# Global attention gated by a six-layer local-window transformer, with residual

A Trainium2 kernel in raw Bass, and a series of changes to it. Each change is traced through the code, then its result is given.

The kernel runs in stages. It normalises and projects the input, computes 16 heads of full attention, projects their output, runs six local-attention layers with gated feed-forward, and finally gates and adds the residual. In the attention stage each head's negated row maximum is split into nmax_hi and nmax_lo, passed through max_scratch in DRAM, and loaded as two extra rows of qs before the exponentials. The layer stage pipelines 96 tiles of 128 tokens over the engines with lags of -1 to 4 steps; kT keeps 32 carried key columns ahead of the 128 new ones, and vtile is a ring of four slots from which the sync queue's DMAs fill the window buffer vwin. Each engine has its own instruction stream, and hand-placed semaphore counts order the shared buffers, in many places also between instructions of one engine.

## The inputs

The reference program's inputs, by name, type and shape:

~~~text
L0_attn_x: float32 [1, 2048, 128]
L0_attn_Wv: float32 [128, 128]
L0_attn_Wk: float32 [128, 128]
L0_attn_Wq: float32 [128, 128]
L0_attn_Wo: float32 [128, 128]
L0_attn_bo: float32 [128]
L0_ffn_Wqkv: float32 [6, 128, 3072]
L0_ffn_q_scale: float32 [6, 64]
L0_ffn_k_scale: float32 [6, 64]
L0_ffn_Wo: float32 [6, 1024, 128]
L0_ffn_ln_g: float32 [6, 128]
L0_ffn_ln_b: float32 [6, 128]
L0_ffn_W1: float32 [6, 128, 682]
L0_ffn_b1: float32 [6, 682]
L0_ffn_W2: float32 [6, 341, 128]
L0_ffn_b2: float32 [6, 128]
~~~

## The kernel

This version passes the check below. Parts that the changes do not touch are left out, as marked.

~~~python
from contextlib import ExitStack
import numpy as np
import concourse.bass as bass
from concourse import mybir
F32 = mybir.dt.float32
F32R = mybir.dt.float32r
BF16 = mybir.dt.bfloat16
ALU = mybir.AluOpType
ACT = mybir.ActivationFunctionType
AX = mybir.AxisListType
P = 128
SEQ = 2048
DIM = 128
TILES = SEQ // P
BANK = 512
GH = 16
GD = DIM // GH
SPLIT = 4 * GD
GBUF = 4
LEAD = 20
PSLOTS = 8
PVB = 2
VCOL = 32
DEPTH = 6
NH = 16
HD = 64
PAIRS = NH // 2
WIN = 32
NWIN = P // WIN
KEYS = 2 * WIN
INNER = NH * HD
FF = int(DIM * 4 * 2 / 3)
FFT = 3
FFL = FF - (FFT - 1) * P
STEPS = DEPTH * TILES
EPS = 1e-5
LAST = 4
def need(eng, sem, value):
    if not isinstance(value, int) or value > 0:
        eng.wait_ge(sem, value)
def layer_of(n):
    l = n // TILES if isinstance(n, int) else (n >> 4)
    return l if isinstance(n, int) else l.with_bounds(min_val=0, max_val=DEPTH - 1)
def build(nc, x, wv, wk, wq, wo, bo, lqkv, lqs, lks, lwo, lg, lb, lw1, lb1, lw2, lb2,
          rope, carry_scale, mask, eye, out):
    scratch = nc.dram_tensor("split_operands", [4, DIM, SEQ], F32, kind="Internal").ap()
    max_scratch = nc.dram_tensor("maxima", [2, TILES, P], F32, kind="Internal").ap()
    persistent = ExitStack()
    def keep(name, shape, dt=F32):
        return persistent.enter_context(nc.sbuf_tensor(name, shape, dt))
    with persistent:
        ident = keep("ident", [P, P])
        X = keep("X", [P, 1 + SEQ])
        att = keep("att", [P, SEQ])
        with ExitStack() as ctx:
            vtok = ctx.enter_context(nc.sbuf_tensor("vtok", [P, TILES, DIM], F32))
            otok = ctx.enter_context(nc.sbuf_tensor("otok", [P, TILES, DIM], F32))
            wout = ctx.enter_context(nc.sbuf_tensor("wout", [P, DIM], F32))
            bout = ctx.enter_context(nc.sbuf_tensor("bout", [P, 1], F32))
# ... lines 60 to 64 left out
def stage_a(nc, x, wq, wk, wv, wo, bo, eye, scratch, ident, X, vtok, wout, bout):
    with ExitStack() as ctx:
        def sb(name, shape, dt=F32):
            return ctx.enter_context(nc.sbuf_tensor(name, shape, dt))
        def sem(name):
            return ctx.enter_context(nc.semaphore(name))
# ... lines 71 to 76 left out
        w = sb("w_in", [P, 3, DIM])
        split = sb("split", [P, 4, SEQ], F32R)
        ps = ctx.enter_context(nc.psum_tensor("psA", [P, 8, BANK], F32))
        x_in, w_in, cst_in, stored = sem("x_in"), sem("w_in_s"), sem("cst_in"), sem("stored")
        v_sum, v_mean, v_xc, v_var, v_rstd, v_xn = (sem(f"v_{n}") for n in ("sum", "mean", "xc", "var", "rstd", "xn"))
        a_sq, p_xt, a_xt, p_qk, v_hi, v_lo, p_v, a_v = (
            sem(n) for n in ("a_sq", "p_xt", "a_xt", "p_qk", "v_hi", "v_lo", "p_v", "a_v"))
        g_zero, a_std = sem("g_zero"), sem("a_std")
        block = ctx.enter_context(nc.Block())
        @block.sync
        def _(sp):
            sp.dma_start(xin[:], x[0].rearrange("(t p) d -> p t d", p=P)).then_inc(x_in, 16)
            sp.dma_start(ident[:], eye).then_inc(cst_in, 16)
            for n, src in enumerate((wq, wk, wv)):
                sp.dma_start(w[:, n, :], src).then_inc(w_in, 16)
            sp.dma_start(wout[:], wo).then_inc(cst_in, 16)
            sp.dma_start(bout[:], bo.rearrange("(d a) -> d a", a=1)).then_inc(cst_in, 16)
            for n in range(4):
                sp.wait_ge(v_hi if n % 2 == 0 else v_lo, 4 * (n // 2 + 1))
                sp.dma_start(scratch[n], split[:, n, :].bitcast(F32)).then_inc(stored, 16)
            sp.wait_ge(stored, 64)
        @block.gpsimd
        def _(pool):
            pool.memset(X[:, 0:1], 0.0).then_inc(g_zero, 1)
        @block.vector
        def _(dve):
# ... lines 103 to 118 left out
            for m in range(8):
                n, c = m // 4, m % 4
                dve.wait_ge(p_qk, m + 1)
                hi, lo = split[:, 2 * n, c * BANK:(c + 1) * BANK], split[:, 2 * n + 1, c * BANK:(c + 1) * BANK]
                dve.tensor_copy(hi, ps[:, m, :]).then_inc(v_hi, 1)
                dve.wait_ge(v_hi, m + 1)
                dve.tensor_tensor(lo, ps[:, m, :], hi.bitcast(F32), ALU.subtract).then_inc(v_lo, 1)
        @block.scalar
        def _(act):
            act.wait_ge(v_xc, 1)
            act.activation(sq[:], xc[:], ACT.Square).then_inc(a_sq, 1)
            act.wait_ge(v_rstd, 1)
            act.activation(std[:], rstd[:], ACT.Sqrt).then_inc(a_std, 1)
            for c in range(4):
                act.wait_ge(p_xt, c + 1)
                act.activation(X[:, 1 + c * BANK:1 + (c + 1) * BANK], ps[:, c, :], ACT.Copy).then_inc(a_xt, 1)
            for c in range(4):
                act.wait_ge(p_v, c + 1)
                act.activation(vtok[:, 4 * c:4 * c + 4, :], ps[:, c, :].rearrange("p (t d) -> p t d", t=4),
                               ACT.Copy).then_inc(a_v, 1)
        @block.tensor
        def _(pe):
# ... lines 141 to 148 left out
            for m in range(8):
                n, c = m // 4, m % 4
                pe.matmul(ps[:, m, :], w[:, n, :], X[:, 1 + c * BANK:1 + (c + 1) * BANK],
                          start=True, stop=True).then_inc(p_qk, 1)
            for t in range(TILES):
                if t % 4 == 0:
                    pe.wait_ge(v_lo, t // 4 + 1)
                last = pe.matmul(ps[:, t // 4, t % 4 * P:(t % 4 + 1) * P], X[:, 1 + t * P:1 + (t + 1) * P],
                                 w[:, 2, :], start=True, stop=True)
                if t % 4 == 3:
                    last.then_inc(p_v, 1)
def stage_b(nc, scratch, max_scratch, ident, vtok, otok):
    WARM = 8
    TOTAL = GH * TILES
    with ExitStack() as ctx:
        def sb(name, shape, dt=F32):
            return ctx.enter_context(nc.sbuf_tensor(name, shape, dt))
        def pb(name, shape):
            return ctx.enter_context(nc.psum_tensor(name, shape, F32))
        def sem(name):
            return ctx.enter_context(nc.semaphore(name))
# ... lines 170 to 184 left out
        loaded = [sem(f"loaded{b}") for b in range(GBUF)]
        max_out, max_rows = sem("max_out"), sem("max_rows")
        g_init, v_init, g_vs = sem("g_init"), sem("v_init"), sem("g_vs")
        p_max, v_red, v_nmax, p_maxt, v_mhi, v_mlo = (
            sem(n) for n in ("p_max", "v_red", "v_nmax", "p_maxt", "v_mhi", "v_mlo"))
        p_exp, a_exp, p_pv, a_oacc, p_ot, v_rden, v_otok = (
            sem(n) for n in ("p_exp", "a_exp", "p_pv", "a_oacc", "p_otr", "v_rdenB", "v_otok"))
        LOADS = 9
        block = ctx.enter_context(nc.Block())
        def walk(eng, step):
            for w in range(WARM):
                step(w, w, 0)
            with eng.Fori(0, 3) as g:
                for k in range(WARM, WARM + 4 * TILES):
                    step(g * (4 * TILES) + k, k, g)
            for w in range(WARM + 12 * TILES, TOTAL):
                step(w, w, 0)
        @block.sync
        def _(sp):
            def load(h, b):
                rows = bass.ds(h * GD, GD)
                for r, (qn, kn) in enumerate(((0, 2), (0, 3), (1, 2), (1, 3))):
                    sp.dma_start(qs[r * GD:(r + 1) * GD, b, :].bitcast(F32), scratch[qn, rows, :]).then_inc(loaded[b], 16)
                    sp.dma_start(ks[r * GD:(r + 1) * GD, b, :].bitcast(F32), scratch[kn, rows, :]).then_inc(loaded[b], 16)
                sp.dma_start(qs[SPLIT:SPLIT + 2, b, :].bitcast(F32), zero2[:].bitcast(F32)).then_inc(loaded[b], 16)
            def put_max(h, b):
                sp.wait_ge(v_mlo, h + 1)
                for r, src in ((0, nmax_hi), (1, nmax_lo)):
                    sp.dma_start(max_scratch[r], src[:].bitcast(F32)).then_inc(max_out, 16)
                sp.wait_ge(max_out, h * 32 + 32)
                sp.dma_start(qs[SPLIT:SPLIT + 2, b, :].bitcast(F32),
                             max_scratch.rearrange("r t q -> r (t q)")).then_inc(max_rows, 16)
            sp.wait_ge(g_init, 3)
            sp.wait_ge(v_init, 4)
            for h in range(GBUF):
                load(h, h)
            put_max(0, 0)
            def head(h, k):
                put_max(h, k % GBUF)
                sp.wait_ge(p_exp, 2 * TILES * h)
                sp.wait_ge(p_pv, (TILES // PVB) * (h - 1) + 1) if k > 1 else None
                load(h + GBUF - 1, (k - 1) % GBUF)
            with sp.Fori(0, 3) as g:
                for k in range(1, 5):
                    head(g * 4 + k, k)
            for h in range(13, GH):
                put_max(h, h % GBUF)
            sp.wait_ge(max_rows, 16 * GH)
        @block.gpsimd
        def _(pool):
            pool.memset(zero2[:].bitcast(F32), 0.0).then_inc(g_init, 1)
            pool.memset(vs[:], 0.0).then_inc(g_init, 1)
            pool.wait_ge(g_init, 2)
            pool.memset(vs[:, :, :, GD:GD + 1], 1.0).then_inc(g_init, 1)
            pool.wait_ge(g_init, 3)
            def values(h, b):
                pool.tensor_copy(vs[:, b, :, 0:GD], vtok[:, :, bass.ds(h * GD, GD)]).then_inc(g_vs, 1)
            values(0, 0)
            values(1, 1)
            with pool.Fori(1, GH // 2) as hh:
                for b in range(2):
                    pool.wait_ge(p_pv, (TILES // PVB) * (hh * 2 + b - 1))
                    values(hh * 2 + b, b)
        @block.vector
        def _(dve):
            for b in range(GBUF):
                dve.memset(qs[:, b, :].bitcast(F32), 0.0)
                dve.memset(ks[:, b, :].bitcast(F32), 0.0).then_inc(v_init, 1)
            dve.wait_ge(v_init, 4)
            dve.memset(ks[SPLIT:SPLIT + 2, :, :].bitcast(F32), 1.0).then_inc(v_init, 1)
            def reduce_tile(u, ku):
                t, b = ku % TILES, ku // TILES % 2
                for c in range(4):
                    dve.wait_ge(p_max, u * 4 + c + 1)
                    dve.tensor_reduce(part[:, b, t, c:c + 1], ps_max[:, c % 2, :], AX.X, ALU.max).then_inc(v_red, 1)
                if t == TILES - 1:
                    dve.wait_ge(v_red, u * 4 + 4)
                    if ku >= TILES:
                        dve.wait_ge(p_maxt, (u - (TILES - 1)) // TILES)
                    dve.tensor_reduce(nmax[:], part[:, b], AX.X, ALU.max, negate=True).then_inc(v_nmax, 1)
            def split_max(h, first):
                dve.wait_ge(p_maxt, h + 1)
                if not first:
                    dve.wait_ge(max_rows, h * 16)
                dve.tensor_copy(nmax_hi[:], ps_misc[0:TILES, 0:P]).then_inc(v_mhi, 1)
                dve.wait_ge(v_mhi, h + 1)
                dve.tensor_tensor(nmax_lo[:], ps_misc[0:TILES, 0:P], nmax_hi[:].bitcast(F32),
                                  ALU.subtract).then_inc(v_mlo, 1)
            def finish_head(h):
                dve.wait_ge(p_ot, h + 1)
                o = ps_misc[:].rearrange("p (s c m) -> p c s m", s=4, c=4)
                dve.reciprocal(rden[:], o[:, :, :, GD]).then_inc(v_rden, 1)
                dve.wait_ge(v_rden, h + 1)
                dve.tensor_tensor(otok[:, :, bass.ds(h * GD, GD)].rearrange("p (c s) d -> p c s d", c=4),
                                  o[:, :, :, 0:GD], rden[:].unsqueeze(3).broadcast_to([P, 4, 4, GD]),
                                  ALU.mult).then_inc(v_otok, 1)
            for u in range(LEAD):
                reduce_tile(u, u)
                if u == TILES + 1:
                    split_max(0, True)
            def step(w, k, lead):
                if not (isinstance(w, int) and w + LEAD >= TOTAL):
                    reduce_tile(w + LEAD, k + LEAD)
                if k % TILES == 1 and k > 1:
                    finish_head(lead * 4 + (k // TILES - 1))
                if k % TILES == 13 and k < TOTAL - TILES:
                    split_max(lead * 4 + (k // TILES + 1), False)
            walk(dve, step)
            finish_head(GH - 1)
        @block.scalar
        def _(act):
            def step(w, k, lead):
                for half in range(2):
                    act.wait_ge(p_exp, w * 2 + half + 1)
                    if k >= PSLOTS:
                        act.wait_ge(p_pv, lead * (4 * TILES // PVB) + (k // PVB - PSLOTS // PVB + 1))
                    act.activation(prob[:, k % PSLOTS, half * 2 * BANK:(half + 1) * 2 * BANK],
                                   ps_exp[:, half, :], ACT.Exp, scale=GD ** -0.5).then_inc(a_exp, 1)
                if k % TILES == 0 and k > 0:
                    save_o(lead * 4 + (k // TILES - 1), k > TILES)
            def save_o(h, later):
                act.wait_ge(p_pv, (h + 1) * (TILES // PVB))
                if later:
                    act.wait_ge(p_ot, h)
                act.activation(oacc[:], ps_o[:], ACT.Copy).then_inc(a_oacc, 1)
            walk(act, step)
            save_o(GH - 1, True)
        @block.tensor
        def _(pe):
            pe.wait_ge(v_init, 5)
            def max_scores(u, ku, c):
                b, t, n = ku // TILES % GBUF, ku % TILES, u * 4 + c
                if t == 0 and c == 0:
                    pe.wait_ge(loaded[b], ((u - ku % (GBUF * TILES)) // (GBUF * TILES) + 1) * (LOADS * 16))
                if ku > 0 or c >= 2:
                    pe.wait_ge(v_red, n - 1)
                pe.matmul(ps_max[:, c % 2, :], qs[:, b, t * P:(t + 1) * P], ks[:, b, c * BANK:(c + 1) * BANK],
                          start=True, stop=True).then_inc(p_max, 1)
            def turn_max(h, first):
                pe.wait_ge(v_nmax, h + 1)
                if not first:
                    pe.wait_ge(v_otok, h - 1) if not isinstance(h, int) or h > 1 else None
                pe.transpose(ps_misc[0:TILES, 0:P], nmax[:], ident[:]).then_inc(p_maxt, 1)
            def turn_o(h):
                pe.wait_ge(a_oacc, h + 1)
                if isinstance(h, int) and h + 2 > GH:
                    pe.wait_ge(v_otok, h)
                else:
                    pe.wait_ge(v_mlo, h + 2)
                for s in range(4):
                    last = pe.transpose(ps_misc[:, s * P:(s + 1) * P], oacc[:, s * P:(s + 1) * P], ident[:])
                last.then_inc(p_ot, 1)
            def exp_scores(w, k, half):
                b, t = k // TILES % GBUF, k % TILES
                if t == 0 and half == 0:
                    pe.wait_ge(max_rows, (w // TILES + 1) * 16)
                if k > 0:
                    pe.wait_ge(a_exp, w * 2 + half - 1)
                for cc in range(2):
                    last = pe.matmul(ps_exp[:, half, cc * BANK:(cc + 1) * BANK], ks[:, b, t * P:(t + 1) * P],
                                     qs[:, b, (2 * half + cc) * BANK:(2 * half + cc + 1) * BANK],
                                     start=True, stop=True)
                last.then_inc(p_exp, 1)
            def value_products(w, k):
# ... lines 349 to 355 left out
                for m in range(PVB):
                    t = (kk + m) % TILES
                    for c in range(4):
                        last = pe.matmul(ps_o[32 * c:32 * c + VCOL, :], vs[:, h % 2, t, :],
                                         prob[:, (kk + m) % PSLOTS, c * BANK:(c + 1) * BANK],
                                         start=(t == 0), stop=(t == TILES - 1), skip_group_check=True)
                last.then_inc(p_pv, 1)
            for u in range(LEAD):
                for c in range(4):
                    max_scores(u, u, c)
                if u == TILES + 1:
                    turn_max(0, True)
            def step(w, k, lead):
                ahead = not (isinstance(w, int) and w + LEAD >= TOTAL)
                for half in range(2):
                    exp_scores(w, k, half)
# ... lines 372 to 383 left out
def stage_c(nc, ident, otok, wout, bout, att):
    with ExitStack() as ctx:
        def sem(name):
            return ctx.enter_context(nc.semaphore(name))
        ot = ctx.enter_context(nc.sbuf_tensor("ot", [P, SEQ], F32))
        ps = ctx.enter_context(nc.psum_tensor("psC", [P, 8, BANK], F32))
# ... lines 390 to 392 left out
        def _(pe):
            for t in range(TILES):
                last = pe.transpose(ps[:, t // 4, t % 4 * P:(t % 4 + 1) * P], otok[:, t, :], ident[:])
                if t % 4 == 3:
                    last.then_inc(p_t, 1)
            for c in range(4):
                pe.wait_ge(a_t, c + 1)
                pe.matmul(ps[:, 4 + c, :], wout[:], ot[:, c * BANK:(c + 1) * BANK],
                          start=True, stop=True).then_inc(p_w, 1)
        @block.scalar
        def _(act):
            for c in range(4):
                act.wait_ge(p_t, c + 1)
                act.activation(ot[:, c * BANK:(c + 1) * BANK], ps[:, c, :], ACT.Copy).then_inc(a_t, 1)
        @block.vector
        def _(dve):
            for c in range(4):
                dve.wait_ge(p_w, c + 1)
                dve.tensor_scalar(att[:, c * BANK:(c + 1) * BANK], ps[:, 4 + c, :], bout[:, 0:1], None,
                                  ALU.add).then_inc(v_w, 1)
            dve.wait_ge(v_w, 4)
def stage_d(nc, lqkv, lqs, lks, lwo, lg, lb, lw1, lb1, lw2, lb2, rope, carry_scale, mask, ident, X):
    with ExitStack() as ctx:
        def sb(name, shape, dt=F32):
            return ctx.enter_context(nc.sbuf_tensor(name, shape, dt))
        def sem(name):
            return ctx.enter_context(nc.semaphore(name))
# ... lines 420 to 435 left out
        Y = sb("Y", [P, 1 + SEQ])
# ... lines 437 to 447 left out
        kT = sb("kT", [P, PAIRS, 2, WIN + P])
        vtile = sb("vtile", [P, 4, INNER])
        vwin = sb("vwin", [P, NWIN, 2, PAIRS, HD])
        mx = sb("mx", [P, NH])
# ... lines 452 to 466 left out
        big = [ctx.enter_context(nc.psum_tensor(f"big{n}", [P, 2 * BANK], F32)) for n in range(3)]
        small = [ctx.enter_context(nc.psum_tensor(f"small{n}", [P, BANK], F32)) for n in range(2)]
        par, cst = sem("par"), sem("cst")
        w_qkv, w_o, w_ff, vmoved = sem("w_qkv"), sem("w_o"), sem("w_ff"), sem("vmoved")
        g_memset, v_memset, v_cst = sem("g_memset"), sem("v_memset"), sem("v_cst")
        (p_tq, p_tk, p_ot, p_q, p_mu, p_k, p_wo, p_v, p_var, p_pt, p_gate, p_a, p_s, p_pv, p_w2) = (
            sem(f"p_{n}") for n in ("tq", "tk", "otD", "q", "mu", "k", "wo", "vD", "var", "pt", "gate", "a", "s",
                                    "pvD", "w2"))
        (a_carry, a_qT, a_kT, a_oT, a_sqq, a_sqk, a_v, a_norm, a_std, a_pT, a_gelu, a_exp) = (
            sem(f"a_{n}") for n in ("carry", "qT", "kT", "oT", "sqq", "sqk", "vD", "norm", "stdD", "pT", "gelu", "expD"))
        (v_q, v_yc, v_ysq, v_ssq, v_k, v_ssk, v_clamp, v_rk, v_y, v_rstd, v_yn0, v_yn, v_hid, v_max, v_sub,
# ... lines 478 to 483 left out
        NPAR, NQKV, NO, NFF, NVM = 15 * DEPTH, 5, 2, 5, 10
        def pipeline(eng, step):
            for i in range(LAST):
                step(i)
            with eng.Fori(LAST, STEPS) as i:
                step(i)
            for i in range(STEPS, STEPS + LAST):
                step(i)
        def on_tile(i, lag):
            n = i - lag
            return None if isinstance(n, int) and not 0 <= n < STEPS else n
        def upto(value):
            return min(value, STEPS) if isinstance(value, int) else value
        @block.sync
        def _(sp):
            def load_qkv(l):
                sp.wait_ge(v_memset, 4)
                for part in range(2):
                    src = lqkv[l, :, part * INNER:(part + 1) * INNER].rearrange("f (s p d) -> f s p d", s=2, d=HD)
                    dst = wqkv[:, part * INNER:(part + 1) * INNER].rearrange("f (p s d) -> f s p d", s=2, d=HD)
                    for s in range(2):
                        sp.dma_start(dst[:, s], src[:, s]).then_inc(w_qkv, 16)
                sp.dma_start(wqkv[:, 2 * INNER:], lqkv[l, :, 2 * INNER:]).then_inc(w_qkv, 16)
            def load_o(l):
                sp.wait_ge(v_memset, 4)
                src = lwo[l].rearrange("(s p d) n -> s d p n", s=2, d=HD)
                for s in range(2):
                    sp.dma_start(wo_sb[s * HD:(s + 1) * HD], src[s]).then_inc(w_o, 16)
            def load_ff(l):
                sp.wait_ge(v_memset, 4)
                for a in range(2):
                    sp.dma_start(w1_sb[:, a, 0:FF], lw1[l, :, a * FF:(a + 1) * FF]).then_inc(w_ff, 16)
                for j in range(FFT):
                    rows = P if j < FFT - 1 else FFL
                    sp.dma_start(w2_sb[0:rows, j, :], lw2[l, j * P:j * P + rows, :]).then_inc(w_ff, 16)
            def move_v(n, r, first=False):
                if first:
                    sp.wait_ge(a_v, n + 1)
                else:
                    sp.wait_ge(p_pv, n)
                sp.wait_ge(g_memset, 2)
                old = (r + 3) & 3
                cur, prev = vtile[:, r:r + 1, :], vtile[:, old:old + 1, :]
                for s in range(2):
                    half = slice(s * PAIRS * HD, (s + 1) * PAIRS * HD)
                    row = s * KEYS
                    dst = vwin[:].rearrange("p c s q d -> p c s (q d)")
                    sp.dma_start(dst[row:row + WIN, 0:1, s, :], prev[P - WIN:P, :, half]).then_inc(vmoved, 16)
                    sp.dma_start(dst[row + WIN:row + KEYS, 0:1, s, :], cur[0:WIN, :, half]).then_inc(vmoved, 16)
                    for c in range(1, NWIN):
                        sp.dma_start(dst[row:row + KEYS, c:c + 1, s, :],
                                     cur[WIN * (c - 1):WIN * (c + 1), :, half]).then_inc(vmoved, 16)
            load_qkv(0)
            load_o(0)
            load_ff(0)
            move_v(0, 0, first=True)
            for t in (1, 2):
                move_v(t, t)
            with sp.Fori(0, 3) as g:
                for t in range(3, 7):
                    move_v(g * 4 + t, t & 3)
            with sp.Fori(1, DEPTH) as l:
                sp.wait_ge(p_v, l * TILES)
                load_qkv(l)
                for t in range(-1, 2):
                    move_v(l * TILES + t, t & 3)
                sp.wait_ge(p_wo, l * TILES)
                load_o(l)
                move_v(l * TILES + 2, 2)
                sp.wait_ge(p_w2, l * TILES)
                load_ff(l)
                with sp.Fori(0, 3) as g:
                    for t in range(3, 7):
                        move_v(l * TILES + g * 4 + t, t & 3)
            move_v(STEPS - 1, 3)
            sp.wait_ge(vmoved, NVM * 16 * STEPS)
        @block.gpsimd
        def _(pool):
            pool.dma_start(rope_sb[:], rope).then_inc(cst, 16)
            pool.dma_start(cscale[:], carry_scale).then_inc(cst, 16)
            pool.dma_start(mask_f[:], mask).then_inc(cst, 16)
            pool.memset(vwin[:], 0.0).then_inc(g_memset, 1)
            pool.memset(vtile[:, 3, :], 0.0).then_inc(g_memset, 1)
            pool.memset(Y[:, 0:1], 0.0).then_inc(g_memset, 1)
            pool.wait_ge(cst, 48)
            pool.wait_ge(par, NPAR * 16)
            pool.wait_ge(v_memset, 4)
            def shift(dst, src, t, before, done, n):
                at = t * P
                pool.tensor_copy(dst[0:P // 2, :], src[0:P // 2, bass.ds(at + 1, P)])
                for s_before, value in before:
                    need(pool, s_before, value)
                pool.tensor_copy(dst[P // 2:P, :], src[P // 2:P, bass.ds(at, P)]).then_inc(done, 1)
                pool.wait_ge(done, n + 1)
            def prepare(n, before):
                t, l = n & (TILES - 1), layer_of(n)
                need(pool, p_v, n)
                shift(xs, X, t, before, g_xs, n)
                need(pool, v_k, n)
                src = rope_sb[:, bass.ds(t, 1), :, :].rearrange("p o k d -> p (o k) d")
                fac = scales[:, bass.ds(l, 1), :, :].rearrange("p o k d -> p (o k) d")
                pool.tensor_tensor(tab[:], src, fac, ALU.mult).then_inc(g_tab, 1)
            def step(i):
# ... lines 587 to 600 left out
                if (n := on_tile(i, -1)) is not None:
                    prepare(n, [(g_mulk, n)])
            prepare(0, [(g_memset, 3)])
            for i in range(LAST):
                step(i)
            with pool.Fori(LAST, STEPS - 1) as i:
                step(i)
            for i in range(STEPS - 1, STEPS + LAST):
                step(i)
        @block.vector
        def _(dve):
# ... lines 612 to 620 left out
            dve.wait_ge(par, NPAR * 16)
            dve.wait_ge(g_memset, 3)
            def rotate(part, ps):
                x3 = ps[:].rearrange("p (h d) -> p h d", d=HD)
                r1 = rot[:, part].rearrange("p (h d) -> p h d", d=HD)
                r2 = rot2[:, part].rearrange("p (h d) -> p h d", d=HD)
                half = HD // 2
                dve.tensor_tensor(r1, x3, tab[:, 2 * part].unsqueeze(1).broadcast_to([P, NH, HD]), ALU.mult)
                for a, b in ((0, half), (half, 0)):
                    last = dve.tensor_tensor(r2[:, :, a:a + half], x3[:, :, b:b + half],
                                             tab[:, 2 * part + 1, a:a + half].unsqueeze(1)
                                             .broadcast_to([P, NH, half]), ALU.mult)
                return last
            def sum_squares(part, n, squares, s_sum):
                dve.wait_ge(squares, n + 1)
                dve.tensor_reduce(ssum[:, part], sq[:, part].rearrange("p (h d) -> p h d", d=HD), AX.X,
                                  ALU.add).then_inc(s_sum, 1)
            def step(i):
# ... lines 639 to 660 left out
                if (n := on_tile(i, 3)) is not None:
                    dve.wait_ge(p_wo, n + 1)
                    cols = bass.ds((n & (TILES - 1)) * P + 1, P)
                    dve.tensor_tensor(Y[:, cols], small[1][:, 0:P], X[:, cols], ALU.add).then_inc(v_y, 1)
                if (n := on_tile(i, 0)) is not None:
# ... lines 666 to 668 left out
                if (n := on_tile(i, 4)) is not None:
# ... lines 670 to 676 left out
                    need(dve, p_a, n)
                    dve.tensor_scalar(yn[:], yn0[:], gcol[:, bass.ds(l, 1)], bcol[:, bass.ds(l, 1)], ALU.mult,
                                      ALU.add).then_inc(v_yn, 1)
                    dve.wait_ge(p_a, n + 1)
                    dve.wait_ge(a_gelu, n + 1)
                    need(dve, p_w2, n)
                    for j in range(FFT):
                        last = dve.scalar_tensor_tensor(
                            out=hid[:, j, :], in0=small[0][:, j * P:(j + 1) * P],
                            scalar=b1col[:, 0, j, bass.ds(l, 1)], in1=gate[:, j, :], op0=ALU.add, op1=ALU.mult)
                    last.then_inc(v_hid, 1)
                if (n := on_tile(i, 1)) is not None:
# ... lines 689 to 709 left out
                if (n := on_tile(i, 4)) is not None:
                    l = layer_of(n)
                    dve.wait_ge(p_w2, n + 1)
                    cols = bass.ds((n & (TILES - 1)) * P + 1, P)
                    dve.scalar_tensor_tensor(out=X[:, cols], in0=small[1][:, 0:P], scalar=b2col[:, bass.ds(l, 1)],
                                             in1=Y[:, cols], op0=ALU.add, op1=ALU.add).then_inc(v_x, 1)
            pipeline(dve, step)
            dve.wait_ge(v_x, STEPS)
        @block.scalar
        def _(act):
# ... lines 720 to 730 left out
            for l in range(DEPTH):
                for a in range(2):
                    for j in range(FFT):
                        rows = P if j < FFT - 1 else FFL
                        src = lb1[l, a * FF + j * P:a * FF + j * P + rows].rearrange("(d o) -> d o", o=1)
                        act.dma_start(b1col[0:rows, a, j, l:l + 1], src).then_inc(par, 16)
            act.wait_ge(par, NPAR * 16)
            act.wait_ge(cst, 48)
            def copy(dst, src):
                return act.activation(dst, src, ACT.Copy)
            def step(i):
                if (n := on_tile(i, 1)) is not None:
                    need(act, p_s, n)
                    need(act, a_kT, n)
                    act.activation(kT[:, :, :, 0:WIN], kT[:, :, :, P:P + WIN], ACT.Copy,
                                   scale=cscale[:, 0:1]).then_inc(a_carry, 1)
                    act.wait_ge(p_tq, n + 1)
                    copy(qT[:].rearrange("p q t -> p (q t)"), big[0][:]).then_inc(a_qT, 1)
                    act.wait_ge(p_tk, n + 1)
                    act.wait_ge(a_carry, n + 1)
                    for s in range(2):
                        rows = slice(s * HD, (s + 1) * HD)
                        last = copy(kT[rows, :, s, WIN:WIN + P], big[1][rows].rearrange("p (q t) -> p q t", t=P))
                    last.then_inc(a_kT, 1)
                if (n := on_tile(i, 3)) is not None:
                    act.wait_ge(p_ot, n + 1)
                    need(act, p_wo, n)
                    copy(oT[:].rearrange("p q t -> p (q t)"), big[2][:]).then_inc(a_oT, 1)
                if (n := on_tile(i, 0)) is not None:
                    for part, ready, summed, done in ((0, p_q, v_ssq, a_sqq), (1, p_k, v_ssk, a_sqk)):
                        act.wait_ge(ready, n + 1)
                        need(act, summed, n)
                        act.activation(sq[:, part], big[part][:], ACT.Square).then_inc(done, 1)
                    act.wait_ge(p_v, n + 1)
                    need(act, vmoved, (n - 2) * (NVM * 16))
                    copy(vtile[:, bass.ds(n & 3, 1), :].rearrange("p o d -> p (o d)"), big[2][:]).then_inc(a_v, 1)
                    act.wait_ge(v_clamp, n + 1)
                    need(act, v_rk, n)
# ... lines 769 to 777 left out
                if (n := on_tile(i, 4)) is not None:
                    act.wait_ge(p_gate, n + 1)
                    need(act, v_hid, n)
                    for j in range(FFT):
                        last = act.activation(gate[:, j, :], small[1][:, j * P:(j + 1) * P], ACT.Gelu,
                                              bias=b1col[:, 1, j, bass.ds(layer_of(n), 1)])
                    last.then_inc(a_gelu, 1)
                if (n := on_tile(i, 1)) is not None:
# ... lines 786 to 791 left out
        def _(pe):
            pe.wait_ge(v_memset, 5)
            pe.wait_ge(v_cst, 2)
            def turn(ps, src):
                for p in range(PAIRS):
                    last = pe.transpose(ps[:, p * P:(p + 1) * P], src[:, p * P:(p + 1) * P], ident[:])
                return last
            def project(ps, part):
                for h in range(2):
                    at = part * INNER + h * BANK
                    last = pe.matmul(ps[:, h * BANK:(h + 1) * BANK], xs[:], wqkv[:, at:at + BANK],
                                     start=True, stop=True)
                return last
            def step(i):
                if (n := on_tile(i, 1)) is not None:
# ... lines 807 to 820 left out
                if (n := on_tile(i, 4)) is not None:
                    pe.wait_ge(g_ys, n + 1)
                    need(pe, v_hid, n)
                    pe.matmul(small[0][:, 0:P], mean_w[:], ys[:], start=True, stop=True).then_inc(p_mu, 1)
                if (n := on_tile(i, 0)) is not None:
                    need(pe, a_kT, i)
# ... lines 827 to 838 left out
                if (n := on_tile(i, 4)) is not None:
                    pe.wait_ge(v_ysq, n + 1)
                    pe.matmul(small[0][:, 0:P], mean_w[:], ysq[:], start=True, stop=True).then_inc(p_var, 1)
                if (n := on_tile(i, 2)) is not None:
                    pe.wait_ge(a_exp, n + 1)
# ... lines 844 to 847 left out
                if (n := on_tile(i, 4)) is not None:
# ... lines 849 to 852 left out
                    for ps, a, done in ((small[1], 1, p_gate), (small[0], 0, p_a)):
                        for j in range(FFT):
                            last = pe.matmul(ps[:, j * P:(j + 1) * P], w1_sb[:, a, j * P:(j + 1) * P], yn[:],
                                             start=True, stop=True)
                        last.then_inc(done, 1)
                if (n := on_tile(i, 1)) is not None:
# ... lines 859 to 876 left out
                if (n := on_tile(i, 2)) is not None:
                    pe.wait_ge(a_pT, n + 1)
                    pe.wait_ge(vmoved, (n + 1) * (NVM * 16))
                    pe.wait_ge(a_v, upto(i + 1))
                    need(pe, a_oT, upto(i - 2))
                    for p in range(PAIRS):
# ... lines 883 to 894 left out
def stage_e(nc, x, ident, X, att, out):
    with ExitStack() as ctx:
        def sem(name):
            return ctx.enter_context(nc.semaphore(name))
        xin = ctx.enter_context(nc.sbuf_tensor("xinE", [P, TILES, DIM], F32))
        g = ctx.enter_context(nc.sbuf_tensor("gE", [P, SEQ], F32))
        z = ctx.enter_context(nc.sbuf_tensor("zE", [P, SEQ], F32))
        res = ctx.enter_context(nc.sbuf_tensor("resE", [P, TILES, DIM], F32))
        ps = ctx.enter_context(nc.psum_tensor("psE", [P, 4, BANK], F32))
# ... lines 904 to 906 left out
        def _(sp):
            sp.dma_start(xin[:], x[0].rearrange("(t p) d -> p t d", p=P)).then_inc(x_in, 16)
            rows = out[0].rearrange("(t p) d -> p t d", p=P)
            for c in range(4):
                sp.wait_ge(v_res, c + 1)
                sp.dma_start(rows[:, 4 * c:4 * c + 4], res[:, 4 * c:4 * c + 4]).then_inc(stored, 16)
            sp.wait_ge(stored, 64)
        @block.scalar
        def _(act):
            for c in range(4):
                act.activation(g[:, c * BANK:(c + 1) * BANK], X[:, 1 + c * BANK:1 + (c + 1) * BANK],
                               ACT.Silu).then_inc(a_g, 1)
        @block.vector
        def _(dve):
            dve.wait_ge(x_in, 16)
            for c in range(4):
                cols = slice(c * BANK, (c + 1) * BANK)
                dve.wait_ge(a_g, c + 1)
                dve.tensor_tensor(z[:, cols], att[:, cols], g[:, cols], ALU.mult).then_inc(v_z, 1)
            for c in range(4):
                dve.wait_ge(p_z, c + 1)
                dve.tensor_tensor(res[:, 4 * c:4 * c + 4], ps[:, c, :].rearrange("p (t d) -> p t d", t=4),
                                  xin[:, 4 * c:4 * c + 4], ALU.add).then_inc(v_res, 1)
        @block.tensor
        def _(pe):
            for t in range(TILES):
                if t % 4 == 0:
                    pe.wait_ge(v_z, t // 4 + 1)
                last = pe.transpose(ps[:, t // 4, t % 4 * P:(t % 4 + 1) * P], z[:, t * P:(t + 1) * P], ident[:])
                if t % 4 == 3:
                    last.then_inc(p_z, 1)
def shape_tables():
# ... lines 939 to 951 left out
    carry = np.tile(base ** (P / (WIN // 2)), 2).reshape(P, 1).astype(f)
# ... lines 953 to 957 left out
_INS = ["L0_attn_x", "L0_attn_Wv", "L0_attn_Wk", "L0_attn_Wq", "L0_attn_Wo", "L0_attn_bo", "L0_ffn_Wqkv",
        "L0_ffn_q_scale", "L0_ffn_k_scale", "L0_ffn_Wo", "L0_ffn_ln_g", "L0_ffn_ln_b", "L0_ffn_W1", "L0_ffn_b1",
        "L0_ffn_W2", "L0_ffn_b2"]
def kernel(**inputs):
# ... lines 962 to 966 left out
    for name in _INS + list(tables):
        a = np.ascontiguousarray(tables[name] if name in tables else inputs[name])
        arrays[f"in_{name}"] = a
        args.append(nc.dram_tensor(f"in_{name}", a.shape, mybir.dt.from_np(a.dtype), kind="ExternalInput").ap())
    out = nc.dram_tensor("out_0", (1, SEQ, DIM), F32, kind="ExternalOutput").ap()
# ... lines 972 to 975 left out
~~~

## The check

Each version is built for the chip and then run in the instruction-level simulator with its race detector on. The run must end, and the outputs must be finite and agree with the reference within bounds. A version can fail by a data race (a PSUM bank conflict among them), a semaphore race, a deadlock, NaN or inf, wrong values, a read of memory that it has not written, or a refusal by the build. The simulator fills memory that was never written with NaN and refuses most reads of bytes that still belong to an earlier tile.

## Change 1, to the kernel above

~~~diff
--- before.py
+++ after.py
@@ -38,6 +38,8 @@
 def need(eng, sem, value):
     if not isinstance(value, int) or value > 0:
         eng.wait_ge(sem, value)
+def in_register(eng, value):
+    return value if isinstance(value, int) else eng.snap(value)
 def layer_of(n):
     l = n // TILES if isinstance(n, int) else (n >> 4)
     return l if isinstance(n, int) else l.with_bounds(min_val=0, max_val=DEPTH - 1)
@@ -207,18 +209,21 @@
                     sp.dma_start(qs[r * GD:(r + 1) * GD, b, :].bitcast(F32), scratch[qn, rows, :]).then_inc(loaded[b], 16)
                     sp.dma_start(ks[r * GD:(r + 1) * GD, b, :].bitcast(F32), scratch[kn, rows, :]).then_inc(loaded[b], 16)
                 sp.dma_start(qs[SPLIT:SPLIT + 2, b, :].bitcast(F32), zero2[:].bitcast(F32)).then_inc(loaded[b], 16)
-            def put_max(h, b):
-                sp.wait_ge(v_mlo, h + 1)
+            def put_max(h, b, first=False):
+                split, taken, out = (in_register(sp, v) for v in (h + 1, h * 16, h * 32 + 32))
+                sp.wait_ge(v_mlo, split)
+                if not first:
+                    sp.wait_ge(max_rows, taken)
                 for r, src in ((0, nmax_hi), (1, nmax_lo)):
                     sp.dma_start(max_scratch[r], src[:].bitcast(F32)).then_inc(max_out, 16)
-                sp.wait_ge(max_out, h * 32 + 32)
+                sp.wait_ge(max_out, out)
                 sp.dma_start(qs[SPLIT:SPLIT + 2, b, :].bitcast(F32),
                              max_scratch.rearrange("r t q -> r (t q)")).then_inc(max_rows, 16)
             sp.wait_ge(g_init, 3)
             sp.wait_ge(v_init, 4)
             for h in range(GBUF):
                 load(h, h)
-            put_max(0, 0)
+            put_max(0, 0, first=True)
             def head(h, k):
                 put_max(h, k % GBUF)
                 sp.wait_ge(p_exp, 2 * TILES * h)
@@ -265,7 +270,7 @@
             def split_max(h, first):
                 dve.wait_ge(p_maxt, h + 1)
                 if not first:
-                    dve.wait_ge(max_rows, h * 16)
+                    dve.wait_ge(max_out, h * 32)
                 dve.tensor_copy(nmax_hi[:], ps_misc[0:TILES, 0:P]).then_inc(v_mhi, 1)
                 dve.wait_ge(v_mhi, h + 1)
                 dve.tensor_tensor(nmax_lo[:], ps_misc[0:TILES, 0:P], nmax_hi[:].bitcast(F32),
@@ -517,13 +522,13 @@
                     rows = P if j < FFT - 1 else FFL
                     sp.dma_start(w2_sb[0:rows, j, :], lw2[l, j * P:j * P + rows, :]).then_inc(w_ff, 16)
             def move_v(n, r, first=False):
-                if first:
-                    sp.wait_ge(a_v, n + 1)
-                else:
+                n, filled, r, old = (in_register(sp, v) for v in (n, n + 1, r, (r + 3) & 3))
+                sp.wait_ge(g_memset, 2)
+                sp.wait_ge(a_v, filled)
+                if not first:
                     sp.wait_ge(p_pv, n)
-                sp.wait_ge(g_memset, 2)
-                old = (r + 3) & 3
-                cur, prev = vtile[:, r:r + 1, :], vtile[:, old:old + 1, :]
+                cur = vtile[:, bass.ds(r, 1), :] if not isinstance(r, int) else vtile[:, r:r + 1, :]
+                prev = vtile[:, bass.ds(old, 1), :] if not isinstance(old, int) else vtile[:, old:old + 1, :]
                 for s in range(2):
                     half = slice(s * PAIRS * HD, (s + 1) * PAIRS * HD)
                     row = s * KEYS
@@ -552,9 +557,8 @@
                 move_v(l * TILES + 2, 2)
                 sp.wait_ge(p_w2, l * TILES)
                 load_ff(l)
-                with sp.Fori(0, 3) as g:
-                    for t in range(3, 7):
-                        move_v(l * TILES + g * 4 + t, t & 3)
+                with sp.Fori(3, TILES - 1) as t:
+                    move_v(l * TILES + t, t & 3)
             move_v(STEPS - 1, 3)
             sp.wait_ge(vmoved, NVM * 16 * STEPS)
         @block.gpsimd
@@ -747,7 +751,6 @@
                     act.wait_ge(p_tq, n + 1)
                     copy(qT[:].rearrange("p q t -> p (q t)"), big[0][:]).then_inc(a_qT, 1)
                     act.wait_ge(p_tk, n + 1)
-                    act.wait_ge(a_carry, n + 1)
                     for s in range(2):
                         rows = slice(s * HD, (s + 1) * HD)
                         last = copy(kT[rows, :, s, WIN:WIN + P], big[1][rows].rearrange("p (q t) -> p q t", t=P))
~~~

The change makes put_max wait on max_rows and split_max on max_out, snaps counts and slots into registers, makes move_v always wait on a_v, rolls the later layers' move_v loop, and drops the scalar engine's a_carry wait. Two things are to be checked: whether kT columns P:P+WIN are read by the carry before being overwritten, and whether nmax_hi, nmax_lo and max_scratch outlive their reads.

For each tile ScalarE issues the carry, which reads `kT[:, :, :, P:P + WIN]`, columns 128 to 159, writes columns 0 to 31 and increments a_carry. It then copies big[0] into qT and writes `kT[rows, :, s, WIN:WIN + P]`, columns 32 to 159, so in its rows all 32 columns that the carry reads are overwritten. The diff deletes the wait on a_carry. The wait left in front, `act.wait_ge(p_tk, n + 1)`, reports that big[1] is filled and does not count the carry. From tile 0 on, the first copy overwrites kT with no semaphore behind the carry's read.

On a chip the strict FIFO and the 1,024-column qT copy between the two should keep the read ahead; what breaks is the check's demand for a semaphore.

At the second place, `dve.wait_ge(max_out, h * 32)` covers the two 16-count DMA reads of nmax_hi and nmax_lo for each of h heads. `sp.wait_ge(max_rows, taken)`, with h * 16, covers h reads of max_scratch. Those buffers hold; kT is a data race.

Verdict: it fails with a data race.

Result: the version failed with a data race.

~~~text
RaceCondition: Single-core race (core 0)
WRITE(kT) without proper synchronization with prior op READ(kT) which is Activation instruction #637, but this WRITE is only synchronized with Activation instructions through #636.
Prior Instruction I-8414 : ACT Activation out=[dt.float32@kT_set:[[2560, 128], [160, 16], [1, 32]]] in=[dt.float32@kT_set+128:[[2560, 128], [160, 16], [1, 32]], 0, dt.float32@cscale_set:[[1, 128], [1, 1]], 0] func=ActivationFunctionType.Copy  update:S[a_carry]++1
Current Instruction I-8418 : ACT Activation wait:S[p_tk]>=1 out=[dt.float32@kT_set+32:[[2560, 64], [320, 8], [1, 128]]] in=[dt.float32@big1_set:[[1024, 64], [1, 1024]], 0, 1, 0] func=ActivationFunctionType.Copy 
~~~

## Change 2, to the kernel above

~~~diff
--- before.py
+++ after.py
@@ -523,7 +523,8 @@
                     sp.wait_ge(p_pv, n)
                 sp.wait_ge(g_memset, 2)
                 old = (r + 3) & 3
-                cur, prev = vtile[:, r:r + 1, :], vtile[:, old:old + 1, :]
+                cur = vtile[:, bass.ds(r, 1), :] if not isinstance(r, int) else vtile[:, r:r + 1, :]
+                prev = vtile[:, bass.ds(old, 1), :] if not isinstance(old, int) else vtile[:, old:old + 1, :]
                 for s in range(2):
                     half = slice(s * PAIRS * HD, (s + 1) * PAIRS * HD)
                     row = s * KEYS
@@ -537,11 +538,8 @@
             load_o(0)
             load_ff(0)
             move_v(0, 0, first=True)
-            for t in (1, 2):
-                move_v(t, t)
-            with sp.Fori(0, 3) as g:
-                for t in range(3, 7):
-                    move_v(g * 4 + t, t & 3)
+            with sp.Fori(1, TILES - 1) as n:
+                move_v(n, n & 3)
             with sp.Fori(1, DEPTH) as l:
                 sp.wait_ge(p_v, l * TILES)
                 load_qkv(l)
@@ -552,9 +550,8 @@
                 move_v(l * TILES + 2, 2)
                 sp.wait_ge(p_w2, l * TILES)
                 load_ff(l)
-                with sp.Fori(0, 3) as g:
-                    for t in range(3, 7):
-                        move_v(l * TILES + g * 4 + t, t & 3)
+                with sp.Fori(3, TILES - 1) as t:
+                    move_v(l * TILES + t, t & 3)
             move_v(STEPS - 1, 3)
             sp.wait_ge(vmoved, NVM * 16 * STEPS)
         @block.gpsimd
~~~

The change replaces the unrolled move_v calls of the first layer and of later layers with rolled Fori loops, indexing vtile with bass.ds where the slot is a register value. Two things are to be checked: whether r and old select in-bounds vtile slots of tiles n and n-1 on every iteration, and whether the p_pv wait orders each move after its vtile fill and the last vwin reads.

vtile has four slots, and ScalarE fills slot `n & 3` with tile n. In the first layer `sp.Fori(1, TILES - 1)` gives n = 1 to 14, the same tiles as t = 1, 2 followed by g * 4 + t. In later layers t runs 3 to 14, and l * TILES is a multiple of 4, so `t & 3` equals the tile's own slot. `old = (r + 3) & 3` is the slot of tile n - 1. Both masks stay in 0 to 3. The moves still number 15 + 5 * 16 + 1 = 96, ten DMAs each, as the final vmoved wait expects.

`sp.wait_ge(p_pv, n)` waits for the value products of tiles 0 to n - 1, the previous readers of vwin. Products of tile n - 1 run at i = n + 1 behind `pe.wait_ge(a_v, upto(i + 1))`, at least n + 1, so tile n is filled. ScalarE refills a slot only after `(n - 2) * (NVM * 16)` counts, when moves n - 4 and n - 3, the slot's two readers, have landed. Move n - 2 cannot add early counts: it waits for p_pv at n - 2, and the products of tile n - 3 wait for vmoved at the same `(n - 2) * (NVM * 16)`. Every access stays ordered.

Verdict: it passes the check.

Result: the version passed the check.

## Change 3, on top of change 2

~~~diff
--- before.py
+++ after.py
@@ -538,8 +538,11 @@
             load_o(0)
             load_ff(0)
             move_v(0, 0, first=True)
-            with sp.Fori(1, TILES - 1) as n:
-                move_v(n, n & 3)
+            for t in (1, 2):
+                move_v(t, t)
+            with sp.Fori(0, 3) as g:
+                for t in range(3, 7):
+                    move_v(g * 4 + t, t & 3)
             with sp.Fori(1, DEPTH) as l:
                 sp.wait_ge(p_v, l * TILES)
                 load_qkv(l)
@@ -744,7 +747,6 @@
                     act.wait_ge(p_tq, n + 1)
                     copy(qT[:].rearrange("p q t -> p (q t)"), big[0][:]).then_inc(a_qT, 1)
                     act.wait_ge(p_tk, n + 1)
-                    act.wait_ge(a_carry, n + 1)
                     for s in range(2):
                         rows = slice(s * HD, (s + 1) * HD)
                         last = copy(kT[rows, :, s, WIN:WIN + P], big[1][rows].rearrange("p (q t) -> p q t", t=P))
~~~

The change restores the partly unrolled move_v loop for the first layer and removes the scalar engine's a_carry wait before the copies into kT. Two things are to be checked: whether the carry's read of kT columns P:P+WIN is ordered before the copies overwrite them, and whether a_kT alone orders the tensor engine's reads of kT columns 0:WIN after the carry's write.

ScalarE's carry for a tile reads the last WIN = 32 of kT's 160 columns, 128 to 159, and writes the first 32. The copies from big[1] then write `kT[rows, :, s, WIN:WIN + P]`, columns 32 to 159, replacing part of what the carry reads. Between them stand the qT copy and the waits on p_tq and p_tk, which report that big[0] and big[1] are ready. The carry's completion is counted by a_carry, and the diff removes the wait on it. At tile 0 the first copy therefore writes kT without a semaphore after the carry's read.

At the second place a_kT is attached to `last`, the s = 1 copy, which follows the carry in a strict FIFO queue; `need(pe, a_kT, i)` holds the tensor engine until that copy is done. The unordered overwrite lies before this increment and is met first.

The restored loop covers tiles 1 to 14 with slots `t & 3`, so it moves the same data as the version it starts from. Silicon should keep the read ahead through the 1,024-column qT copy; the check's race rule is still broken.

Verdict: it fails with a data race.

Result: the version failed with a data race.

~~~text
RaceCondition: Single-core race (core 0)
WRITE(kT) without proper synchronization with prior op READ(kT) which is Activation instruction #637, but this WRITE is only synchronized with Activation instructions through #636.
Prior Instruction I-8381 : ACT Activation out=[dt.float32@kT_set:[[2560, 128], [160, 16], [1, 32]]] in=[dt.float32@kT_set+128:[[2560, 128], [160, 16], [1, 32]], 0, dt.float32@cscale_set:[[1, 128], [1, 1]], 0] func=ActivationFunctionType.Copy  update:S[a_carry]++1
Current Instruction I-8385 : ACT Activation wait:S[p_tk]>=1 out=[dt.float32@kT_set+32:[[2560, 64], [320, 8], [1, 128]]] in=[dt.float32@big1_set:[[1024, 64], [1, 1024]], 0, 1, 0] func=ActivationFunctionType.Copy 
~~~
